# A change to a kernel

A Trainium2 kernel in raw Bass. Each change is traced through the code before it is run; then its result is given, and at the end why.

## The inputs

The reference program's inputs, by name, type and shape:

~~~text
x: float32 [6250, 256]
src: int32 [200000]
dst: int32 [200000]
edge_weight: float32 [200000]
L0_gnn_weight: float32 [256, 256]
L0_gnn_bias: float32 [256]
L0_mix_Wq: float32 [256, 256]
L0_mix_bq: float32 [256]
L0_mix_Wk: float32 [256, 256]
L0_mix_bk: float32 [256]
L0_mix_Wv: float32 [256, 256]
L0_mix_bv: float32 [256]
L0_mix_Wo: float32 [256, 256]
L0_mix_bo: float32 [256]
L0_mix_W1: float32 [256, 1024]
L0_mix_b1: float32 [1024]
L0_mix_W2: float32 [1024, 256]
L0_mix_b2: float32 [256]
L0_mix_ln1_g: float32 [256]
L0_mix_ln1_b: float32 [256]
L0_mix_ln2_g: float32 [256]
L0_mix_ln2_b: float32 [256]
L0_ffn_gamma: float32 [256]
L0_ffn_beta: float32 [256]
L0_ffn_Wr: float32 [256, 8]
L0_ffn_br: float32 [8]
L0_ffn_W1: float32 [8, 256, 512]
L0_ffn_b1: float32 [8, 512]
L0_ffn_W2: float32 [8, 512, 256]
L0_ffn_b2: float32 [8, 256]
~~~

## The kernel

This version passes the check below. Parts that the changes do not touch are left out, as marked.

~~~python
import concourse.bass as bass
from concourse import mybir
from contextlib import ExitStack
F32 = mybir.dt.float32
BF16 = mybir.dt.bfloat16
F16 = mybir.dt.float16
F32R = mybir.dt.float32r
I32 = mybir.dt.int32
I16 = mybir.dt.int16
U32 = mybir.dt.uint32
ALU = mybir.AluOpType
ACT = mybir.ActivationFunctionType
AX = mybir.AxisListType.X
ds = bass.ds
P = 128
N = 6250
NE = 200000
D = 256
KC = D // P
NH = 8
DH = D // NH
FF = 1024
FC = FF // P
E = 8
H = 512
HC = H // P
EPS = 1e-5
NB = -(-N // P)
LASTN = N - (NB - 1) * P
GB = 4
FULL = NB // GB
# ... lines 32 to 77 left out
ZEROS = 400
assert KP * RUN <= DUMP
# ... lines 80 to 85 stand in the diff
    return b * 5 // 6
def kv_at(s):
    return [b for b in range(NB) if kv_step(b) == s]
def local(g, s):
    return s - (BEGIN + g * EVERY)
TOPK = 2
PT = 2 * P
CAP = NB * P + PT
# ... lines 94 to 114 left out
def wait(eng, sem, value, passed=None):
# ... lines 116 to 119 left out
class Chain:
    def __init__(self, eng, sem, passed=None):
        self.eng, self.sem, self.base, self.off, self.k, self.passed = eng, sem, 0, 0, 0, passed
    def __call__(self, ins, apart=False):
        self.k += 1
        ins.then_inc(self.sem, 1)
        (wait_apart if apart else wait)(self.eng, self.sem, self.off + (self.base + self.k), self.passed)
# ... lines 127 to 157 left out
WHOLE = float(1 << 23)
def program(nc, x, src, dst, edge_weight, gnn_w, gnn_b, Wq, bq, Wk, bk, Wv, bv, Wo, bo,
# ... lines 160 to 166 stand in the diff
    with ctx:
        def sem(name):
            return ctx.enter_context(nc.semaphore(name))
        def alloc(stack, name, shape, dt=F32):
            return stack.enter_context(nc.sbuf_tensor(name, shape, dt))
# ... lines 172 to 175 left out
        b1_cols = alloc(ctx, "b1_cols", [P, E, HC])
        ps = [ctx.enter_context(nc.psum_tensor(f"ps{i}", [P, 512], F32)) for i in range(8)]
        early = ExitStack()
        wg_sb = alloc(early, "wg_sb", [P, KC, D])
        wkv_sb = alloc(early, "wkv_sb", [P, KC, 2 * D])
        wq_sb = alloc(early, "wq_sb", [P, KC, D])
        wo_sb = alloc(early, "wo_sb", [P, KC, D])
        w1_sb = alloc(early, "w1_sb", [P, KC, FF])
        w2_sb = alloc(early, "w2_sb", [P, FC, D])
        bkv_b = alloc(early, "bkv_b", [P, 2 * D])
        row_b = alloc(early, "row_b", [P, 7, D])
# ... lines 187 to 194 stand in the diff
        stats = alloc(early, "stats", [P, GB, 6])
        gmv = alloc(early, "gmv", [P, GB, 2])
        grs = alloc(early, "grs", [P, GB])
        fmv = alloc(early, "fmv", [P, GB, 2])
        frs = alloc(early, "frs", [P, GB])
# ... lines 200 to 209 left out
        before = alloc(sorting, "before", [P, DUP, DUP, CH], BF16)
        fresh = alloc(sorting, "fresh", [P, CH, NB + 1])
        k16 = alloc(sorting, "k16", [P, 2])
        zeros = alloc(sorting, "zeros", [P, ZEROS], BF16)
# ... lines 214 to 245 left out
        xn1 = alloc(sorting, "xn1", [P, GB, D])
        xnT1 = alloc(sorting, "xnT1", [P, KC, GB * P])
# ... lines 248 to 261 left out
        rows = [alloc(early, f"rows{h}", [P, HALF, D]) for h in range(ROWS)]
        hot = [alloc(early, f"hot{h}", [P, HALF, P]) for h in range(HOTS)]
# ... lines 264 to 275 stand in the diff
        tmp = qneg[:, :, :].rearrange("p c n -> p (c n)").rearrange("p (t d) -> p t d", d=D)
        fin = alloc(early, "fin", [P, GB, D])
        h1 = alloc(early, "h1", [P, GB, D])
        hT = xnT
        uT = alloc(early, "uT", [P, FC, GB * P])
# ... lines 281 to 283 left out
        vaug = h1[:, :, :].rearrange("p t d -> p (t d)")[:, 0:2 * KC * (P + 4)].rearrange("p (a c e) -> p a c e", a=2, c=KC)
        R = alloc(early, "R", [P, NB + 1, D])
# ... lines 286 to 338 left out
        xb = [work[:, 3 + k, :].rearrange("p (t d) -> p t d", d=D) for k in range(2)]
# ... lines 340 to 342 left out
        mixw_in = sem("mixw_in")
# ... lines 344 to 354 left out
        z_ready = sem("z_ready")
# ... lines 356 to 367 left out
        xn_done = sem("xn_done")
        tr_done = sem("tr_done")
        trc_done = sem("trc_done")
        kv_done = sem("kv_done")
# ... lines 372 to 385 left out
        kvbd_done = sem("kvbd_done")
        iota_done = sem("iota_done")
# ... lines 388 to 410 stand in the diff
        qphi_done = sem("qphi_done")
        att_done = sem("att_done")
        attn_done = sem("attn_done")
        wo_done = sem("wo_done")
        var1_done = sem("var1_done")
        std1_done = sem("std1_done")
        h1_done = sem("h1_done")
        trh_done = sem("trh_done")
        trhc_done = sem("trhc_done")
        ff1_done = sem("ff1_done")
        relu_done = sem("relu_done")
# ... lines 422 to 461 left out
        xb_in = [sem(f"xb_in{k}") for k in range(2)]
# ... lines 463 to 466 left out
        MIXW_DMAS = 18
        LATE_DMAS = 4
        SCAT_ALL = NQ * CH // STREAMS * 16
        STORES = 16 * (FULL + 1)
# ... lines 471 to 478 left out
        def blocks(g):
            return GB if g < FULL else 1
        def stores_before(g, k):
            return 16 * len(range(k, g + 1, 3))
        def sends_before(g, k):
            return sum(16 * TOPK * blocks(n) for n in range(k, g + 1, ZB))
# ... lines 485 to 488 left out
        def _(sp):
# ... lines 490 to 495 left out
            def load_x(to, g, nb, done):
                if nb == GB:
                    sp.dma_start(to[:, :, :], x[ds(g * (GB * P), GB * P), :].rearrange("(t p) d -> p t d", p=P)).then_inc(done, 16)
                else:
                    sp.dma_start(to[0:LASTN, 0, :], x[FULL * GB * P:N, :]).then_inc(done, 16)
            load_x(xin, 0, GB, x_in)
            for w, a in ((wg_sb[:, :, :], gnn_w), (wkv_sb[:, :, 0:D], Wk), (wkv_sb[:, :, D:2 * D], Wv),
                         (wq_sb[:, :, :], Wq), (wo_sb[:, :, :], Wo), (w1_sb[:, :, :], W1), (w2_sb[:, :, :], W2)):
                sp.dma_start(w, a.rearrange("(c p) n -> p c n", p=P)).then_inc(mixw_in, 16)
            for n, a in enumerate((bo, b2, ln1_g, ln1_b, ln2_g, ln2_b, gnn_b)):
                sp.dma_start(row_b[:, n, :], a.partition_broadcast(P)).then_inc(mixw_in, 16)
            sp.dma_start(bkv_b[:, 0:D], bk.partition_broadcast(P)).then_inc(mixw_in, 16)
            sp.dma_start(bkv_b[:, D:2 * D], bv.partition_broadcast(P)).then_inc(mixw_in, 16)
# ... lines 509 to 524 stand in the diff
            table = slots[0:NSLOT, :].rearrange("(g p) c -> p g c", p=P)
            def load_slots(w):
# ... lines 527 to 529 left out
                lo = FIRST if w == 0 else 0
# ... lines 531 to 556 stand in the diff
                sp.dma_start(br_b[:, :], br.partition_broadcast(P)).then_inc(late_in, 16)
# ... lines 558 to 560 left out
            def store_resid(g):
                row = g * (GB * P)
                sp.wait_ge(mix_done, g + 1)
                sp.dma_start(resid[row:row + blocks(g) * P, :].rearrange("(t p) d -> p t d", p=P),
                             fin[:, 0:blocks(g), :]).then_inc(resid_stored, 16)
# ... lines 566 to 588 stand in the diff
                    first_tail_loads()
            store_resid(FULL)
            def store_v(g):
                row = g * (GB * P)
                sp.wait_ge(v_done, g + 1)
                if g < FULL:
                    sp.dma_start(out[row:row + GB * P, :].rearrange("(t p) d -> p t d", p=P),
                                 y[g % 3][:, :, :]).then_inc(v_stored[g % 3], 16)
                else:
# ... lines 598 to 604 stand in the diff
                    sp.wait_ge(v_stored[g % 3], stores_before(g - 3, g % 3))
                    load_rows(y[g % 3], resid, g, y_in[g % 3])
            store_v(0)
            load_xb(2)
            sp.wait_ge(resid_stored, STORES)
# ... lines 610 to 617 left out
            def load_pair(i):
# ... lines 619 to 627 left out
                row = sp.value_load(row_i[0:1, i:i + 1], min_val=0, max_val=E * CAP)
                sp.dma_start(zt[i % RING][:, 0:width(i), :],
                             routed[ds(row, width(i) * P), :].rearrange("(t p) c -> p t c", p=P)).then_inc(zt_in[i % RING], 16)
# ... lines 631 to 646 left out
        def _(pool):
            seq = Chain(pool, pool_seq)
            pool.memset(zeros[:, :], 0.0).then_inc(z_ready, 1)
# ... lines 650 to 654 left out
            pool.iota(blank[:, :, :].rearrange("p t c -> p (t c)").bitcast(I16).rearrange("p (t c) -> p t c", c=RECW)[:, :, RECW - 1],
                      [[1, ZW0 // RECW]], base=0, channel_multiplier=0).then_inc(z_ready, 1)
# ... lines 657 to 702 left out
            pool.wait_ge(sup_stored, STORES)
# ... lines 704 to 773 left out
        def _(pe):
            pe.wait_ge(consts, 1)
            pe.wait_ge(z_ready, 1)
# ... lines 777 to 797 left out
            pe.matmul(counts, lhsT=zeros[:, 0:P], rhs=zeros[:, 0:NB * CH], start=False, stop=True).then_inc(tot_done, 1)
# ... lines 799 to 801 left out
            def transposes(nb, source, banks, done):
                for c in range(KC):
                    for j in range(nb):
                        last = pe.transpose(ps[banks[c]][:, j * P:(j + 1) * P], source[:, j, c * P:(c + 1) * P], ident[:, :])
                last.then_inc(done, 1)
# ... lines 807 to 847 left out
            def products(i, j):
                if j == 0:
                    pe.wait_ge(trc_done, i + 1)
# ... lines 851 to 856 left out
            def turn(i, nb):
                pe.wait_ge(xn_done, i + 1)
                if not (isinstance(i, int) and i == 0):
                    pe.wait_ge(trc_done, i)
# ... lines 861 to 876 left out
            pe.wait_ge(mixw_in, 16 * MIXW_DMAS)
# ... lines 878 to 887 left out
            def sum_half(s):
                h, o = s % ROWS, s % HOTS
                pe.wait_ge(hot_done, s + 1)
                for q in range(UNITS):
# ... lines 892 to 894 left out
                    for t in range(2):
# ... lines 896 to 914 stand in the diff
                n = P if b < NB - 1 else LASTN
# ... lines 916 to 918 left out
                                     rhs=vaug[0:n, b % 2, c, 0:P + 1], start=False, stop=False, skip_group_check=True)
# ... lines 920 to 929 stand in the diff
                T = nb * P
# ... lines 931 to 935 left out
                for hh in range(KC):
                    pe.matmul(ps[6 + hh][:, 0:T], lhsT=kvbd[:, hh, :], rhs=qphi[:, hh, 0:T], start=True, stop=True)
                    last = pe.matmul(ps[4 + hh][:, 0:T], lhsT=ksel[:, hh, :], rhs=qphi[:, hh, 0:T], start=True, stop=True)
# ... lines 939 to 946 left out
            def hidden(n, nb, chunks):
                T = nb * P
                if 0 in chunks:
                    pe.wait_ge(trhc_done, n + 1)
                for f in chunks:
                    if f >= 2:
                        pe.wait_ge(relu_done, n * FC + (f - 1))
                    for c in range(KC):
                        last = pe.matmul(ps[4 + f % 2][:, 0:T], lhsT=w1_sb[:, c, f * P:(f + 1) * P], rhs=hT[:, c, 0:T],
                                         start=(c == 0), stop=(c == KC - 1))
                    last.then_inc(ff1_done, 1)
            def contracted(n, j, nb):
                if j == 0:
                    pe.wait_ge(relu_done, n * FC + FC)
                for f in range(FC):
                    last = pe.matmul(ps[6 + j // 2][:, (j % 2) * D:(j % 2 + 1) * D], lhsT=uT[:, f, j * P:(j + 1) * P],
                                     rhs=w2_sb[:, f, :], start=(f == 0), stop=(f == FC - 1))
# ... lines 964 to 976 stand in the diff
                    accumulate(NB - 1)
                    pe.matmul(ps[7][:, 0:2 * (P + 4)], lhsT=ones[:, :], rhs=nought[:, 0:2 * (P + 4)],
# ... lines 979 to 1008 stand in the diff
                    for j in range(nb):
# ... lines 1010 to 1018 left out
            def ranked(g, nb):
                pe.wait_ge(mask_done, g + 1)
                row = either[:, 0:nb, :].rearrange("p t e -> p (t e)")
                pe.matmul(ps[7][:, 0:nb * E], lhsT=tri_l[:, :], rhs=row, start=True, stop=True)
                pe.matmul(ps[7][:, GB * E:(GB + nb) * E], lhsT=ones[:, :], rhs=row, start=True, stop=True).then_inc(rank_done, 1)
# ... lines 1024 to 1089 left out
        def _(act):
            act.wait_ge(z_ready, 2)
# ... lines 1092 to 1105 left out
            def copy_transposed(n, nb, banks, wait, to, done):
                T = nb * P
                act.wait_ge(wait, n + 1)
                for c in range(KC):
                    last = act.activation(to[:, c, 0:T], ps[banks[c]][:, 0:T], ACT.Copy)
                last.then_inc(done, 1)
# ... lines 1112 to 1128 left out
            def count(q):
                if not (isinstance(q, int) and q == 0):
                    act.wait_ge(t1v_done, q)
                act.activation(nrun[:, :, 1:NB + 1], tally[:, ds(q * CH, CH), :], ACT.Copy,
# ... lines 1133 to 1135 left out
            def take(i, j, nb):
# ... lines 1137 to 1140 left out
                if j == nb - 1:
                    act.wait_ge(sup_read, i * GB + nb)
                    act.dma_start(support[ds(i * (GB * P), nb * P), :].rearrange("(t p) d -> p t d", p=P),
                                  sup_sb[:, 0:nb, :]).then_inc(sup_stored, 16)
            def deviate(i, nb):
                act.wait_ge(x_in, i * 16 + 16)
                if not (isinstance(i, int) and i == 0):
                    act.wait_ge(tr_done, i)
                for j in range(nb):
                    last = act.activation(xn1[:, j, :], xin[:, j, :], ACT.Copy, accum_out=total[:, 0, j:j + 1])
                last.then_inc(moments_done, 1)
                act.wait_ge(moments_done, i * 3 + 1)
                act.activation(fmv[:, 0:nb, 0], total[:, 0, 0:nb], ACT.Copy, scale=1.0 / D)
                act.activation(less_mean[:, 0:nb], total[:, 0, 0:nb], ACT.Copy, scale=-1.0 / D).then_inc(moments_done, 1)
                act.wait_ge(moments_done, i * 3 + 2)
                for j in range(nb):
                    last = act.activation(xn1[:, j, :], xin[:, j, :], ACT.Square, bias=less_mean[:, j:j + 1],
# ... lines 1158 to 1160 left out
                act.activation(frs[:, 0:nb], total[:, 1, 0:nb], ACT.Sqrt, bias=eps_col[:, 0:1], scale=1.0 / D).then_inc(std_done, 1)
            def normalise(i, nb):
# ... lines 1163 to 1168 stand in the diff
            def pair(i, nb, nxt, kept):
                if not (isinstance(i, int) and i == 0):
# ... lines 1171 to 1179 left out
                if nxt:
                    normalise(i + 1, nxt)
# ... lines 1182 to 1187 stand in the diff
            deviate(0, GB)
            normalise(0, GB)
            copy_transposed(0, GB, (4, 7), tr_done, xnT1, trc_done)
# ... lines 1191 to 1204 left out
            def keys(b):
                if b >= 2:
                    act.wait_ge(acc_done, b - 1)
                act.wait_ge(kraw_done, b + 1)
# ... lines 1209 to 1215 stand in the diff
                if s + AHEAD_HOT < STEPS_G:
# ... lines 1217 to 1233 stand in the diff
                            act.activation(qneg[:, hh, 0:nb * P], qneg[:, hh, 0:nb * P], ACT.Exp).then_inc(qexp_done, 1)
# ... lines 1235 to 1242 stand in the diff
            def turned(g):
                T = blocks(g) * P
                act.wait_ge(zt_done, g + 1)
                for c in range(KC):
                    last = act.activation(zT[:, c, 0:T], ps[4 + c][:, 0:T], ACT.Copy)
                last.then_inc(ztc_done, 1)
            def deviation(g):
                nb = blocks(g)
                act.wait_ge(var_t, g + 1)
                act.activation(lrs[:, g % 2, 0:nb], lrs[:, g % 2, 0:nb], ACT.Sqrt).then_inc(std_t, 1)
            def odds(g):
                nb = blocks(g)
# ... lines 1255 to 1285 left out
            def take_up(i):
# ... lines 1287 to 1292 left out
                act.activation(w1_sel[q][:, :], w_all[:, ds(e, 1), 0, :].rearrange("p e n -> p (e n)"), ACT.Copy).then_inc(w1_done, 1)
# ... lines 1294 to 1313 left out
        def _(dve):
# ... lines 1315 to 1337 left out
            def flag(q, k, n, kept=False):
                if not kept:
                    dve.wait_ge(oh_read, n - 1)
                dve.tensor_tensor(out=flagged(q, k, kept),
                                  in0=bkt[:, ds(q * BATCH, BATCH)].rearrange("p (j c) -> p j c", c=CH)[:, :, None, :].to_broadcast([P, JT, NB, CH]),
                                  in1=iota_b[:, None, :, :].to_broadcast([P, JT, NB, CH]), op=ALU.is_equal).then_inc(oh_done, 1)
# ... lines 1344 to 1354 left out
            dve.tensor_tensor(out=gspan[:, 1, :], in0=gspan[:, 0, :], in1=gcount[:, :], op=ALU.subtract).then_inc(gspan_done, 1)
# ... lines 1356 to 1384 left out
            def position(q, k, kept):
# ... lines 1386 to 1389 left out
                dve.scalar_tensor_tensor(out=rank[:, :, :], in0=first[:, :, 0:NB].rearrange("p c b -> p b c"), scalar=float(RUN),
                                         in1=ps[1][:, 0:NB * CH].rearrange("p (b c) -> p b c", c=CH),
                                         op0=ALU.mult, op1=ALU.add).then_inc(t1v_done, 1)
# ... lines 1393 to 1403 left out
                seq(dve.scalar_tensor_tensor(out=low_b[:, :], in0=pos[:, :], scalar=float(HIGHS), in1=high_b[:, :],
                                             op0=ALU.add, op1=ALU.subtract))
            def spread_out(q, k):
# ... lines 1407 to 1409 left out
                seq(dve.tensor_tensor(out=place[:, :, :, :], in0=low3.to_broadcast([P, JT, RUN, CH]),
                                      in1=iota_r[:, None, :, :].to_broadcast([P, JT, RUN, CH]), op=ALU.is_equal))
                dve.tensor_tensor(out=piece[:, :, 0:KP, :], in0=high3.to_broadcast([P, JT, KP, CH]),
                                  in1=iota_k[:, None, :, :].to_broadcast([P, JT, KP, CH]), op=ALU.is_equal)
                dve.tensor_tensor(out=spread[:, :, :, :, :].rearrange("p j r f c -> p (j r) f c"),
                                  in0=place[:, :, :, :].rearrange("p j r c -> p (j r) c")[:, :, None, :].to_broadcast([P, JT * RUN, NF, CH]),
                                  in1=fields[:, ds(q * JT, JT), :, :].rearrange("p j f c -> p j (f c)")[:, :, None, :].to_broadcast([P, JT, RUN, NF * CH]),
                                  op=ALU.mult).then_inc(op_done, 1)
            def moments(source, nb, m, done):
                for j in range(nb):
                    last = dve.bn_stats(out=stats[:, j, :], in_=source[:, j, :])
                seq(last, apart=True)
                for j in range(nb):
                    last = dve.bn_aggr(out=m[:, j, :], in_=stats[:, j, :])
                last.then_inc(done, 1)
# ... lines 1425 to 1432 stand in the diff
                if not kept:
                    flag(i * 2 + 1, 1, i * 2 + (NQ + 1))
# ... lines 1435 to 1444 left out
            dve.wait_ge(mixw_in, 16 * MIXW_DMAS)
# ... lines 1446 to 1452 left out
            def close_keys():
                dve.wait_ge(kvacc_done, 1)
                for c in range(KC):
                    o = c * (P + 4)
                    seq(dve.tensor_copy(out=ksum[:, c:c + 1], in_=ps[7][:, o + P:o + P + 1]))
                    seq(dve.scalar_tensor_tensor(out=kvbd[:, c, :], in0=bkv_b[:, D + c * P:D + (c + 1) * P], scalar=ksum[:, c:c + 1],
                                                 in1=ps[7][:, o:o + P], op0=ALU.mult, op1=ALU.add))
# ... lines 1460 to 1463 left out
            def wide(row, nb):
                return row_b[:, row:row + 1, :].to_broadcast([P, nb, D])
# ... lines 1466 to 1487 left out
            def select(s):
# ... lines 1489 to 1492 left out
                dve.tensor_tensor(out=is_low[h][:, :, :], in0=iota_x[:, :, :],
                                  in1=t_low[a][:, None, col:col + HALF].to_broadcast([P, P, HALF]), op=ALU.is_equal).then_inc(is_low_done, 1)
            def carry_on(s):
# ... lines 1496 to 1498 left out
                for q in range(UNITS):
                    for t in range(2):
                        g = s * HALF + q * 2 + t
                        there = R[:, ds(where[q * 2 + t], 1), :].rearrange("p a d -> p (a d)")
                        if g:
                            dve.wait_ge(carried, g)
# ... lines 1505 to 1519 stand in the diff
            def phi(b):
                dve.wait_ge(kexp_done, b + 1)
                if b >= 2:
# ... lines 1523 to 1541 stand in the diff
                for hh in range(KC):
                    dve.tensor_scalar(out=qneg[:, hh, 0:T], in0=ps[4 + hh][:, 0:T], scalar1=bq_col[:, hh:hh + 1], scalar2=0.0,
                                      op0=ALU.add, op1=ALU.min).then_inc(qneg_done, 1)
                    last = dve.tensor_scalar(out=qphi[:, hh, 0:T], in0=ps[4 + hh][:, 0:T], scalar1=bq_col[:, hh:hh + 1], scalar2=0.0,
                                             op0=ALU.add, op1=ALU.max)
                seq(last)
                for hh in range(KC):
                    dve.wait_ge(qexp_done, n * KC + (hh + 1))
                    last = dve.tensor_tensor(out=qphi[:, hh, 0:T], in0=qphi[:, hh, 0:T], in1=qneg[:, hh, 0:T], op=ALU.add)
                last.then_inc(qphi_done, 1)
            def weigh_heads(n, nb, step):
                T = nb * P
                if step == 0:
                    dve.wait_ge(att_done, n + 1)
                    for hh in range(KC):
                        last = dve.tensor_scalar(out=attnT[:, hh, 0:T], in0=ps[4 + hh][:, 0:T], scalar1=1e-6, scalar2=None, op0=ALU.add)
                    seq(last)
                    dve.reciprocal(out=attnT[:, 0, 0:T], in_=attnT[:, 0, 0:T])
                else:
                    seq(dve.reciprocal(out=attnT[:, 1, 0:T], in_=attnT[:, 1, 0:T]))
                    for hh in range(KC):
                        last = dve.tensor_tensor(out=attnT[:, hh, 0:T], in0=ps[6 + hh][:, 0:T], in1=attnT[:, hh, 0:T], op=ALU.mult)
                    last.then_inc(attn_done, 1)
            def add_halves(nb, to, base, banks):
                for q in range(-(-nb // 2)):
                    w = min(2, nb - 2 * q)
                    last = dve.tensor_tensor(out=to[:, 2 * q:2 * q + w, :], in0=base[:, 2 * q:2 * q + w, :],
                                             in1=ps[banks + q][:, 0:w * D].rearrange("p (t d) -> p t d", d=D), op=ALU.add)
                return last
            def layer_norm(n, nb, t, m, r, std_ready, rows_gb, to):
                dve.wait_ge(std_ready, n + 1)
                seq(dve.reciprocal(out=r[:, 0:nb], in_=r[:, 0:nb]))
                for j in range(nb):
                    last = dve.scalar_tensor_tensor(out=t[:, j, :], in0=t[:, j, :], scalar=m[:, j, 0:1], in1=row_b[:, rows_gb[0], :],
                                                    op0=ALU.subtract, op1=ALU.mult)
                seq(last)
                for j in range(nb):
                    last = dve.scalar_tensor_tensor(out=to[:, j, :], in0=t[:, j, :], scalar=r[:, j:j + 1], in1=row_b[:, rows_gb[1], :],
                                                    op0=ALU.mult, op1=ALU.add)
                return last
            def finish(g, nb):
                seq(layer_norm(g, nb, fin, fmv, frs, std2_done, (4, 5), fin))
                dve.wait_ge(xf_in, g * 16 + 16)
                dve.tensor_tensor(out=fin[:, 0:nb, :], in0=fin[:, 0:nb, :], in1=xf[:, 0:nb, :], op=ALU.add).then_inc(mix_done, 1)
            for s in range(STREAMS):
                dve.wait_ge(scattered[s], SCAT_ALL)
            dve.wait_ge(sup_stored, STORES)
# ... lines 1589 to 1592 left out
            convert(0, FIRST)
# ... lines 1594 to 1600 stand in the diff
                last = dve.tensor_copy(out=dest_i[:, k * w:(k + 1) * w], in_=ps[k][:, 0:w])
            last.then_inc(dest_done, 1)
            dve.wait_ge(dest_done, 1)
            dve.wait_ge(r_zero, 16)
            select(2)
            for s in range(STEPS_G):
# ... lines 1607 to 1609 left out
                if s % WIN == 1 and s // WIN + 1 < NWIN:
# ... lines 1611 to 1618 stand in the diff
                for g in range(FULL + 1):
                    l, nb = local(g, s), blocks(g)
                    if l == 13:
# ... lines 1622 to 1624 left out
                        add_halves(nb, fin, h1, 6).then_inc(fin_read, 1)
# ... lines 1626 to 1640 stand in the diff
                        seq(add_halves(nb, tmp, xn, 4))
                        moments(tmp, nb, gmv, var1_done)
                    if l == 7:
                        layer_norm(g, nb, tmp, gmv, grs, std1_done, (2, 3), h1).then_inc(h1_done, 1)
                    if l == 9:
                        dve.wait_ge(trh_done, g + 1)
                        dve.tensor_tensor(out=h1[:, 0:nb, :], in0=h1[:, 0:nb, :], in1=wide(1, nb), op=ALU.add)
            def read(g):
                k, nb = g % 3, blocks(g)
                dve.wait_ge(xb_in[g % 2], 16 * (g // 2 + 1))
                dve.wait_ge(y_in[k], 16 * (g // 3 + 1))
                base = xb[g % 2]
                seq(dve.tensor_tensor(out=base[:, 0:nb, :], in0=R[:, g * GB:g * GB + nb, :], in1=base[:, 0:nb, :], op=ALU.add))
                dve.scalar_tensor_tensor(out=y[k][:, 0:nb, :], in0=base[:, 0:nb, :], scalar=0.0, in1=y[k][:, 0:nb, :],
                                         op0=ALU.max, op1=ALU.add).then_inc(v_done, 1)
            def spread_of(g):
                k, nb = g % 3, blocks(g)
# ... lines 1658 to 1660 left out
                seq(last, apart=True)
# ... lines 1662 to 1664 left out
                dve.tensor_scalar(out=lrs[:, g % 2, 0:nb], in0=lmv[:, g % 2, 0:nb, 1], scalar1=1.0 + EPS, scalar2=EPS * EPS,
                                  op0=ALU.mult, op1=ALU.add).then_inc(var_t, 1)
# ... lines 1667 to 1681 left out
            def prefer(n):
# ... lines 1683 to 1692 left out
                dve.tensor_tensor(out=gw[:, 0:nb, 0], in0=top[:, 0:nb, 1], in1=top[:, 0:nb, 0], op=ALU.subtract).then_inc(gap_done, 1)
# ... lines 1694 to 1804 left out
            def choose(i):
# ... lines 1806 to 1811 left out
                dve.tensor_copy(out=b1_sel[q][:, :], in_=b1_cols[:, ds(e, 1), :].rearrange("p e f -> p (e f)")).then_inc(picked, 1)
# ... lines 1813 to 1872 left out
~~~

## The check

Each version is built for the chip and then run in the instruction-level simulator with its race detector on. The run must end, and the outputs must be finite and agree with the reference within bounds. A version can fail by a data race, a semaphore race, a deadlock, NaN or inf, wrong values, a read of memory that it has not written, or a refusal by the build. The simulator fills memory that was never written with NaN and refuses most reads of bytes that still belong to an earlier tile. The race detector takes semaphore waits and drains, with what follows from them, as order. Queue order serves between TensorE's matmuls and transposes, except in the row-tile case below; on another engine it does not order a compute instruction's write after an earlier compute instruction's read, whatever the distance. It also counts as data races, when nothing orders them, two engines on one PSUM bank and 32-partition quadrant, reads included; two matmuls from different row tiles of one tiling mode into one bank and quadrant; and two Pool instructions in which different Q7 cores both read or both write the same 16 partitions, the cores being counted from each operand's start partition. A wait on an engine's compute instruction covers its earlier compute instructions. Most reads of SBUF or PSUM bytes last written under another tensor's name are refused, padding included.

## Change 1, to the kernel above

~~~diff
--- before.py
+++ after.py
@@ -80,6 +80,7 @@
 KV_LAST = (NB - 1) * 5 // 6
 BEGIN = KV_LAST + 2
 EVERY = 12
+CHUNKS = {8: range(0, 2), 9: range(2, 5), 10: range(5, FC)}
 LOADED = BEGIN + FULL * EVERY + 12
 assert BEGIN + FULL * EVERY + 16 < STEPS_G
 def kv_step(b):
@@ -160,7 +161,8 @@
             W1, b1, W2, b2, ln1_g, ln1_b, ln2_g, ln2_b, gamma, beta, Wr, br, eW1, eb1, eW2, eb2, out):
     support = nc.dram_tensor("support", (NB * P, D), F32).ap()
     slots = nc.dram_tensor("slots", (NSLOT + STREAMS * DUMP, RECW), BF16).ap()
-    xnb = nc.dram_tensor("xnb", (NB * P, D), F32).ap()
+    xnr = nc.dram_tensor("xnr", (NB * P, D), F32).ap()
+    xnt = nc.dram_tensor("xnt", ((FULL + 1) * P, KC * GB * P), F32).ap()
     resid = nc.dram_tensor("resid", (NB * P, D), F32).ap()
     routed = nc.dram_tensor("routed", (E * CAP + PT, ZW), F32).ap()
     ctx = ExitStack()
@@ -187,8 +189,6 @@
         bq_col = alloc(early, "bq_col", [P, KC])
         b1_col = alloc(early, "b1_col", [P, FC])
         blockones = alloc(early, "blockones", [P, P])
-        mv = alloc(early, "mv", [P, NB, 2])
-        rstd = alloc(early, "rstd", [P, NB])
         kvbd = alloc(early, "kvbd", [P, KC, P])
         ksum = alloc(early, "ksum", [P, KC])
         ksel = alloc(early, "ksel", [P, KC, P])
@@ -264,12 +264,13 @@
         is_low = [alloc(early, f"is_low{h}", [P, P, HALF], BF16) for h in range(2)]
         iota_x = alloc(early, "iota_x", [P, P, HALF], BF16)
         nought = alloc(early, "nought", [P, 2 * (P + 4)])
-        apart = alloc(early, "apart", [P, 432 - E * HC])
-        xa = alloc(early, "xa", [P, GB, D])
+        apart = alloc(early, "apart", [P, 432 - E * HC + 160])
+        qT = alloc(early, "qT", [P, KC, GB * P])
         xf = alloc(early, "xf", [P, GB, D])
         xn = alloc(early, "xn", [P, GB, D])
-        xb2 = alloc(early, "xb2", [P, GB, D])
+        kT1 = alloc(early, "kT1", [P, KC, GB * P])
         xnT = alloc(early, "xnT", [P, KC, GB * P])
+        kT = (xnT, kT1)
         qneg = alloc(early, "qneg", [P, KC, GB * P])
         qphi = alloc(early, "qphi", [P, KC, GB * P])
         attnT = xnT
@@ -388,23 +389,19 @@
         flags_done = sem("flags_done")
         flags_summed = sem("flags_summed")
         dest_done = sem("dest_done")
-        xa_in = sem("xa_in")
+        kt_in = [sem(f"kt_in{k}") for k in range(2)]
+        qt_in = sem("qt_in")
+        xn_in = sem("xn_in")
+        xnr_stored = sem("xnr_stored")
+        xnt_stored = sem("xnt_stored")
         xf_in = sem("xf_in")
         conv_done = sem("conv_done")
         is_low_done = sem("is_low_done")
         hot_done = sem("hot_done")
-        kxn_done = sem("kxn_done")
-        ktr_done = sem("ktr_done")
-        ktrc_done = sem("ktrc_done")
         scale_done = sem("scale_done")
         summed = sem("summed")
         carried = sem("carried")
         r_zero = sem("r_zero")
-        xn2_done = sem("xn2_done")
-        xnb_ready = sem("xnb_ready")
-        xnb_stored = sem("xnb_stored")
-        tr2_done = sem("tr2_done")
-        trc2_done = sem("trc2_done")
         q_done = sem("q_done")
         qneg_done = sem("qneg_done")
         qexp_done = sem("qexp_done")
@@ -509,16 +506,28 @@
             with nc.allow_non_contiguous_dma(reason="bias columns, a few kilobytes"):
                 sp.dma_start(bq_col[:, :], bq.rearrange("(c p) -> p c", p=P)).then_inc(mixw_in, 16)
                 sp.dma_start(b1_col[:, :], b1.rearrange("(c p) -> p c", p=P)).then_inc(mixw_in, 16)
+            def keep_rows(g, nb):
+                sp.dma_start(xnr[ds(g * (GB * P), nb * P), :].rearrange("(t p) d -> p t d", p=P),
+                             xn1[:, 0:nb, :]).then_inc(xnr_stored, 16)
+            def keep_turned(g):
+                sp.wait_ge(trc_done, g + 1)
+                sp.dma_start(xnt[ds(g * P, P), :], xnT1[:, :, :].rearrange("p c n -> p (c n)")).then_inc(xnt_stored, 16)
             with sp.Fori(1, FULL) as g:
                 sp.wait_ge(xn_done, g)
                 load_x(xin, g, GB, x_in)
+                keep_rows(g - 1, GB)
+                keep_turned(g - 1)
             sp.wait_ge(xn_done, FULL)
             load_x(xin, FULL, 1, x_in)
+            keep_rows(FULL - 1, GB)
+            keep_turned(FULL - 1)
+            sp.wait_ge(xn_done, FULL + 1)
+            keep_rows(FULL, 1)
+            keep_turned(FULL)
             sp.wait_ge(op_done, KEPT)
             sp.wait_ge(oh_read, NQ + KEPT)
-            sp.wait_ge(z_ready, 1)
-            sp.dma_start(R[:, :, :].rearrange("p a d -> p (a d)").bitcast(BF16).rearrange("p (a w) -> p a w", w=ZEROS),
-                         zeros[:, None, :].to_broadcast([P, (NB + 1) * D * 2 // ZEROS, ZEROS])).then_inc(r_zero, 16)
+            sp.wait_ge(mixw_in, 16 * MIXW_DMAS)
+            sp.dma_start(R[:, :, :], row_b[:, 6:7, :].to_broadcast([P, NB + 1, D])).then_inc(r_zero, 16)
             for s in range(STREAMS):
                 sp.wait_ge(scattered[s], SCAT_ALL)
             sp.wait_ge(sup_stored, STORES)
@@ -531,26 +540,33 @@
                 sp.dma_start(raws[w % 2][:, lo:n, :], table[:, w * WT + lo:w * WT + n, :]).then_inc(raw_in[w % 2], 16)
             sp.dma_start(raws[0][:, 0:FIRST, :], table[:, 0:FIRST, :]).then_inc(first_in, 16)
             load_slots(0)
-            load_x(xa, 0, GB, xa_in)
+            sp.wait_ge(xnt_stored, STORES)
+            sp.wait_ge(xnr_stored, STORES)
+            def load_turned(to, g, done):
+                T = blocks(g) * P
+                sp.dma_start(to[:, :, 0:T], xnt[g * P:(g + 1) * P, :].rearrange("p (c n) -> p c n", c=KC)[:, :, 0:T]).then_inc(done, 16)
+            load_turned(kT[0], 0, kt_in[0])
+            load_turned(kT[1], 1, kt_in[1])
             load_slots(1)
-            load_x(xf, 0, GB, xf_in)
+            load_turned(qT, 0, qt_in)
             with nc.allow_non_contiguous_dma(reason="bias columns, a few kilobytes"):
                 for e in range(E):
                     sp.dma_start(b1_cols[:, e, :], eb1[e, :].rearrange("(f p) -> p f", p=P)).then_inc(cols_in, 16)
             def load_rows(to, a, g, done):
                 row = g * (GB * P)
                 sp.dma_start(to[:, 0:blocks(g), :], a[row:row + blocks(g) * P, :].rearrange("(t p) d -> p t d", p=P)).then_inc(done, 16)
+            load_rows(xn, xnr, 0, xn_in)
+            load_x(xf, 0, GB, xf_in)
             def load_expert(e):
                 for n, (w, chunks) in enumerate(((eW1, KC), (eW2, HC))):
                     sp.dma_start(w_all[:, e, n, :].rearrange("p (c n) -> p c n", c=chunks),
                                  w[e, :, :].rearrange("(c p) n -> p c n", p=P)).then_inc(weights_in, 16)
             def first_tail_loads():
                 sp.wait_ge(ff2_done, FULL + 1)
-                sp.wait_ge(xnb_stored, STORES)
                 sp.wait_ge(resid_stored, 16 * FULL)
                 for g in range(3):
                     if g < 2:
-                        load_rows(xb[g], xnb, g, xb_in[g])
+                        load_rows(xb[g], xnr, g, xb_in[g])
                     load_rows(y[g], resid, g, y_in[g])
                 for k, a in enumerate((gamma, beta)):
                     sp.dma_start(lrow_b[:, k, :], a.partition_broadcast(P)).then_inc(late_in, 16)
@@ -566,23 +582,19 @@
             for s in range(STEPS_G + 2):
                 for b in kv_at(s):
                     g = b // GB + 1
-                    if b % GB == 0 and g <= FULL:
-                        sp.wait_ge(kxn_done, g)
-                        load_x(xa, g, blocks(g), xa_in)
-                    if b % GB == 0 and g == FULL + 1:
-                        sp.wait_ge(kxn_done, g)
-                        load_x(xa, 0, GB, xa_in)
+                    if b % GB == 0 and 2 <= g <= FULL:
+                        sp.wait_ge(kv_done, (g - 1) * GB)
+                        load_turned(kT[g % 2], g, kt_in[g % 2])
                 if s % WIN == 2 and s // WIN + 2 < NWIN:
                     load_slots(s // WIN + 2)
                 for g in range(FULL + 1):
-                    if local(g, s) == -1:
-                        row = g * (GB * P)
-                        sp.wait_ge(xnb_ready, g + 1)
-                        sp.dma_start(xnb[row:row + blocks(g) * P, :].rearrange("(t p) d -> p t d", p=P),
-                                     xb2[:, 0:blocks(g), :]).then_inc(xnb_stored, 16)
-                        if g < FULL:
-                            load_x(xa, g + 1, blocks(g + 1), xa_in)
-                    if local(g, s) == 18 and g < FULL:
+                    if local(g, s) == 2 and g < FULL:
+                        sp.wait_ge(q_done, g + 1)
+                        load_turned(qT, g + 1, qt_in)
+                    if local(g, s) == 7 and g < FULL:
+                        sp.wait_ge(var1_done, g + 1)
+                        load_rows(xn, xnr, g + 1, xn_in)
+                    if local(g, s) == 21 and g < FULL:
                         store_resid(g)
                         load_x(xf, g + 1, blocks(g + 1), xf_in)
                 if s == LOADED + 1:
@@ -598,7 +610,7 @@
                     sp.dma_start(out[row:N, :], y[g % 3][0:LASTN, 0, :]).then_inc(v_stored[g % 3], 16)
             def load_xb(g):
                 if g <= FULL:
-                    load_rows(xb[g % 2], xnb, g, xb_in[g % 2])
+                    load_rows(xb[g % 2], xnr, g, xb_in[g % 2])
             def load_y(g):
                 if g <= FULL:
                     sp.wait_ge(z_done, g - 2)
@@ -896,19 +908,14 @@
                         last = pe.matmul(ps[q][:, t * D:(t + 1) * D], lhsT=hot[o][:, q * 2 + t, :], rhs=rows[h][:, q * 2 + t, :],
                                          start=True, stop=True)
                     last.then_inc(summed, 1)
-            def turn_keys(g):
-                pe.wait_ge(kxn_done, g + 1)
-                if g:
-                    pe.wait_ge(ktrc_done, g)
-                transposes(blocks(g), xn, (4, 5), ktr_done)
             def key_value(b):
                 g, j = b // GB, b % GB
-                pe.wait_ge(ktrc_done, g + 1)
+                pe.wait_ge(kt_in[g % 2], (g // 2 + 1) * 16)
                 if b:
                     pe.wait_ge(kraw_done, b)
                     pe.wait_ge(v_read, b)
                 for c in range(KC):
-                    last = pe.matmul(ps[6][:, :], lhsT=xnT[:, c, j * P:(j + 1) * P], rhs=wkv_sb[:, c, :],
+                    last = pe.matmul(ps[6][:, :], lhsT=kT[g % 2][:, c, j * P:(j + 1) * P], rhs=wkv_sb[:, c, :],
                                      start=(c == 0), stop=(c == KC - 1))
                 last.then_inc(kv_done, 1)
             def accumulate(b):
@@ -920,10 +927,12 @@
                 last.then_inc(acc_done, 1)
             def query(n, nb):
                 T = nb * P
-                pe.wait_ge(trc2_done, n + 1)
+                pe.wait_ge(qt_in, n * 16 + 16)
+                if n:
+                    pe.wait_ge(relu_done, n * FC)
                 for hh in range(KC):
                     for c in range(KC):
-                        last = pe.matmul(ps[4 + hh][:, 0:T], lhsT=wq_sb[:, c, hh * P:(hh + 1) * P], rhs=xnT[:, c, 0:T],
+                        last = pe.matmul(ps[4 + hh][:, 0:T], lhsT=wq_sb[:, c, hh * P:(hh + 1) * P], rhs=qT[:, c, 0:T],
                                          start=(c == 0), stop=(c == KC - 1))
                 last.then_inc(q_done, 1)
             def attention(n, nb, prev):
@@ -964,13 +973,17 @@
                 if j == nb - 1:
                     last.then_inc(ff2_done, 1)
             pe.matmul(ps[7][:, 0:2 * (P + 4)], lhsT=ones[:, :], rhs=nought[:, 0:2 * (P + 4)], start=True, stop=False)
-            turn_keys(0)
             for s in range(STEPS_G):
+                for g in range(FULL + 1):
+                    l, nb = local(g, s), blocks(g)
+                    if l == 1:
+                        query(g, nb)
+                    if l == 8:
+                        pe.wait_ge(h1_done, g + 1)
+                        transposes(nb, h1, (6, 7), trh_done)
                 sum_half(s)
                 for b in kv_at(s):
                     key_value(b)
-                    if b % GB == GB - 1:
-                        turn_keys(b // GB + 1)
                     if b:
                         accumulate(b - 1)
                 if s == KV_LAST + 1:
@@ -979,30 +992,18 @@
                               start=False, stop=True).then_inc(kvacc_done, 1)
                 for g in range(FULL + 1):
                     l, nb = local(g, s), blocks(g)
-                    if l == 9 or l == 10:
-                        hidden(g, nb, range((l - 9) * 4, (l - 8) * 4))
+                    if l in CHUNKS:
+                        hidden(g, nb, CHUNKS[l])
                     if l == 11:
                         for j in range(min(2, nb)):
                             contracted(g, j, nb)
                     if l == 12:
                         for j in range(2, nb):
                             contracted(g, j, nb)
-                    if l == -1:
-                        pe.wait_ge(xn2_done, g + 1)
-                        if g:
-                            pe.wait_ge(relu_done, g * FC)
-                        else:
-                            pe.wait_ge(ktrc_done, FULL + 1)
-                        transposes(nb, xn, (4, 5), tr2_done)
-                    if l == 0:
-                        query(g, nb)
                     if l == 2:
                         attention(g, nb, g)
                     if l == 5:
                         projected(g, nb)
-                    if l == 8:
-                        pe.wait_ge(h1_done, g + 1)
-                        transposes(nb, h1, (6, 7), trh_done)
             def turned(g, nb):
                 pe.wait_ge(z_done, g + 1)
                 for c in range(KC):
@@ -1163,6 +1164,7 @@
                 act.wait_ge(scale_done, i + 1)
                 if not (isinstance(i, int) and i == 0):
                     act.wait_ge(tr_done, i)
+                    act.wait_ge(xnr_stored, i * 16)
                 for j in range(nb):
                     last = act.activation(xn1[:, j, :], xin[:, j, :], ACT.Identity, bias=shift1[:, j:j + 1], scale=frs[:, j:j + 1])
                 last.then_inc(xn_done, 1)
@@ -1182,6 +1184,7 @@
                 if nb or nxt:
                     count(i * 2 + 2)
                 if nxt:
+                    act.wait_ge(xnt_stored, i * 16 + 16)
                     copy_transposed(i + 1, nxt, (4, 7), tr_done, xnT1, trc_done)
                     take(i + 1, 0, nxt)
             count(0)
@@ -1209,7 +1212,6 @@
                 act.activation(vaug[:, b % 2, :, 0:P], ps[6][:, D:2 * D].rearrange("p (c e) -> p c e", c=KC), ACT.Copy).then_inc(v_read, 1)
                 act.activation(kneg[:, b % 2, :], kraw[:, b % 2, :], ACT.Exp)
                 act.activation(krelu[:, b % 2, :], kraw[:, b % 2, :], ACT.Relu).then_inc(kexp_done, 1)
-            copy_transposed(0, GB, (4, 5), ktr_done, xnT, ktrc_done)
             for s in range(AHEAD_HOT):
                 weigh_edges(s)
             for s in range(STEPS_G):
@@ -1217,17 +1219,15 @@
                     weigh_edges(s + AHEAD_HOT)
                 for b in kv_at(s):
                     keys(b)
-                    if b % GB == GB - 1:
-                        copy_transposed(b // GB + 1, blocks(b // GB + 1), (4, 5), ktr_done, xnT, ktrc_done)
                 for g in range(FULL + 1):
                     l, nb = local(g, s), blocks(g)
-                    if l == 9 or l == 10:
-                        for f in range((l - 9) * 4, (l - 8) * 4):
+                    if l == 8:
+                        copy_transposed(g, nb, (6, 7), trh_done, hT, trhc_done)
+                    if l in CHUNKS:
+                        for f in CHUNKS[l]:
                             act.wait_ge(ff1_done, g * FC + (f + 1))
                             act.activation(uT[:, f, 0:nb * P], ps[4 + f % 2][:, 0:nb * P], ACT.Relu,
                                            bias=b1_col[:, f:f + 1]).then_inc(relu_done, 1)
-                    if l == -1:
-                        copy_transposed(g, nb, (4, 5), tr2_done, xnT, trc2_done)
                     if l == 1:
                         for hh in range(KC):
                             act.wait_ge(qneg_done, g * KC + (hh + 1))
@@ -1235,8 +1235,6 @@
                     if l == 6:
                         act.wait_ge(var1_done, g + 1)
                         act.activation(grs[:, 0:nb], gmv[:, 0:nb, 1], ACT.Sqrt, bias=eps_col[:, 0:1]).then_inc(std1_done, 1)
-                    if l == 8:
-                        copy_transposed(g, nb, (6, 7), trh_done, hT, trhc_done)
                     if l == 14:
                         act.wait_ge(var2_done, g + 1)
                         act.activation(frs[:, 0:nb], fmv[:, 0:nb, 1], ACT.Sqrt, bias=eps_col[:, 0:1]).then_inc(std2_done, 1)
@@ -1425,8 +1423,6 @@
             def normalise(i, nb):
                 dve.wait_ge(std_done, i + 1)
                 seq(dve.reciprocal(out=frs[:, 0:nb], in_=frs[:, 0:nb]))
-                dve.tensor_copy(out=mv[:, ds(i * GB, nb), 0], in_=fmv[:, 0:nb, 0])
-                dve.tensor_copy(out=rstd[:, ds(i * GB, nb)], in_=frs[:, 0:nb])
                 dve.scalar_tensor_tensor(out=shift1[:, 0:nb], in0=fmv[:, 0:nb, 0], scalar=-1.0, in1=frs[:, 0:nb],
                                          op0=ALU.mult, op1=ALU.mult).then_inc(scale_done, 1)
             def pair(i, nb, nxt, kept):
@@ -1505,15 +1501,6 @@
                         if t == 0:
                             dve.wait_ge(summed, s * UNITS + q + 1)
                         dve.tensor_tensor(out=there, in0=there, in1=ps[q][:, t * D:(t + 1) * D], op=ALU.add).then_inc(carried, 1)
-            def widen_keys(g):
-                dve.wait_ge(xa_in, g * 16 + 16)
-                if g:
-                    dve.wait_ge(ktr_done, g)
-                for j in range(blocks(g)):
-                    b = g * GB + j
-                    last = dve.tensor_scalar(out=xn[:, j, :], in0=xa[:, j, :], scalar1=mv[:, b, 0:1], scalar2=rstd[:, b:b + 1],
-                                             op0=ALU.subtract, op1=ALU.mult)
-                last.then_inc(kxn_done, 1)
             def keys(b):
                 dve.wait_ge(kv_done, b + 1)
                 dve.tensor_tensor(out=kraw[:, b % 2, :], in0=ps[6][:, 0:D], in1=bkv_b[:, 0:D], op=ALU.add).then_inc(kraw_done, 1)
@@ -1523,19 +1510,6 @@
                     dve.wait_ge(acc_done, b - 1)
                 dve.scalar_tensor_tensor(out=kphi[:, b % 2, :], in0=kneg[:, b % 2, :], scalar=1.0, in1=krelu[:, b % 2, :],
                                          op0=ALU.min, op1=ALU.add).then_inc(kphi_done, 1)
-            def widen(n, nb):
-                dve.wait_ge(xa_in, (FULL + 1 + n) * 16 + 16)
-                if n == 0:
-                    dve.wait_ge(ktr_done, FULL + 1)
-                for j in range(nb):
-                    b = n * GB + j
-                    last = dve.tensor_scalar(out=xn[:, j, :], in0=xa[:, j, :], scalar1=mv[:, b, 0:1], scalar2=rstd[:, b:b + 1],
-                                             op0=ALU.subtract, op1=ALU.mult)
-                last.then_inc(xn2_done, 1)
-                dve.wait_ge(xn2_done, n + 1)
-                if n:
-                    dve.wait_ge(xnb_stored, n * 16)
-                dve.tensor_tensor(out=xb2[:, 0:nb, :], in0=xn[:, 0:nb, :], in1=wide(6, nb), op=ALU.add).then_inc(xnb_ready, 1)
             def queries(n, nb):
                 T = nb * P
                 dve.wait_ge(q_done, n + 1)
@@ -1594,7 +1568,6 @@
             dve.tensor_scalar(out=gflags[0:NB, :], in0=iota_g[0:NB, :], scalar1=gcol[0:NB, 0:1],
                               scalar2=None, op0=ALU.is_ge).then_inc(flags_done, 1)
             dve.memset(vaug[:, :, :, P:P + 1], 1.0)
-            widen_keys(0)
             dve.wait_ge(flags_summed, 1)
             for k in range(NPART):
                 w = NG // NPART
@@ -1611,8 +1584,6 @@
                     convert(s // WIN + 1)
                 for b in kv_at(s):
                     keys(b)
-                    if b % GB == 0 and b // GB < FULL:
-                        widen_keys(b // GB + 1)
                     phi(b)
                 if s == KV_LAST + 1:
                     close_keys()
@@ -1626,15 +1597,14 @@
                     if l == 14:
                         dve.wait_ge(fin_read, g + 1)
                         moments(fin, nb, fmv, var2_done)
-                    if l == (17 if g < FULL else 16):
+                    if l == (20 if g < FULL else 16):
                         finish(g, nb)
-                    if l == -2:
-                        widen(g, nb)
                     if l == 1:
                         queries(g, nb)
                     if l in (3, 4):
                         weigh_heads(g, nb, l - 3)
                     if l == 5:
+                        dve.wait_ge(xn_in, g * 16 + 16)
                         seq(dve.tensor_tensor(out=xn[:, 0:nb, :], in0=xn[:, 0:nb, :], in1=wide(0, nb), op=ALU.add))
                     if l == 6:
                         dve.wait_ge(wo_done, g + 1)
~~~

### Trace

1. Hunks in order.
- `CHUNKS` splits the hidden layer over l = 8, 9, 10.
- DRAM `xnb` becomes `xnr` and `xnt`.
- `mv`, `rstd`, `xa`, `xb2` go; `qT`, `kT1`, a larger `apart` and the tuple `kT = (xnT, kT1)` come.
- Semaphores `kt_in`, `qt_in`, `xn_in`, `xnr_stored`, `xnt_stored` replace the `kxn`/`ktr`/`xn2`/`tr2`/`xnb` ones.
- SP: `keep_rows` stores `xn1`, `keep_turned` stores `xnT1`; `R` is filled from `row_b` row 6.
- SP: preloads and step loads read the stored tensors; the tail reads `xnr`.
- PE: the key and query transposes go; `query` moves to l = 1 and, with the l = 8 transposes, ahead of `sum_half`.
- ACT: waits on the stores in `normalise` and `pair`; key and query copies go; the l = 8 copy moves ahead.
- DVE: `widen_keys` and `widen` go; `finish` moves to l = 20; l = 5 waits on `xn_in`.

2. Sizes. N = 6250 gives NB = 49, FULL = 12, LASTN = 106, and STORES = 16·13 = 208. `qT` and `kT1` are 4096 bytes per partition each, as were `xa` and `xb2`. `mv` and `rstd` freed 392 + 196 = 588 bytes, and `apart` grew by 640. These sizes differ by only 52 bytes; the whole total cannot be formed from the printed lines.

3. Do the stores deadlock with the ACT waits? In the loop, g = 1 waits `xn_done` 1, loads x group 1, stores rows 0, waits `trc_done` 1, stores turned 0. ACT supplies `xn_done` 1 and `trc_done` 1 through `normalise(0)` and `copy_transposed(0, ...)` without needing a store. For i = 0, `copy_transposed(1)` waits `xnt_stored` 16, posted by turned 0. The middle trip g = 6 has the same shape. The last group is stored after `xn_done` 13 and `trc_done` 13; both semaphores reach 208. No cycle appears.

4. `xnT1` reuse: its writer `copy_transposed(i + 1)` is preceded by `act.wait_ge(xnt_stored, i * 16 + 16)`, meaning all i+1 stores so far. That is the full count for stores 0..i, so this reuse is ordered. The last store sends all 512 columns although only 128 are new; the others were written by group 11, so they are initialised.

5. `xn1` reuse. Readers are the PE transposes and now the DMA `xn1[:, 0:nb, :]` in `keep_rows`. Which instructions write `xn1`? `normalise` does, and it gains `act.wait_ge(xnr_stored, i * 16)`. `deviate` also does: `act.activation(xn1[:, j, :], xin[:, j, :], ACT.Copy, accum_out=...)`, and again with `ACT.Square`. It uses `xn1` as a scratch output. Its printed waits before the first write are `x_in >= i*16+16` and `tr_done >= i`, and the diff adds nothing there.

6. Run i = 1. SP sees `xn_done` 1, issues the load of x group 1, then issues `keep_rows(0)`. `deviate(1)` may start once `x_in` reaches 32 and `tr_done` reaches 1. The load was issued before the row store, and neither semaphore says anything about that store finishing reading. The first ACT wait that covers row store 0 is in `normalise(1)`: `xnr_stored >= 16`. `normalise(1)` needs `scale_done` 2, which rests on the deviation `deviate(1)` computes, so `deviate(1)` comes before that wait.

7. Could something else order it? The wait in `normalise(0)` is absent for i = 0. For i = 6, `normalise(5)` waited 80, covering stores 0..4; `deviate(6)` overwrites rows that store 5 reads. `xnt_stored` counts another DMA: even when ACT has seen turned store i, the Trainium skill's DMA page says completion is not FIFO per issuing engine, and that each DMA's own full completion count is the signal. Several lines of `pair` are left out, but the only increment of `xnr_stored` is in `keep_rows`, and its only waits are in `normalise` and SP's much later `sp.wait_ge(xnr_stored, STORES)`. An old semaphore in an unseen line likely does not carry that completion to ACT before `deviate(i)`. The store of `xn1` and the scratch write of `deviate` are therefore unordered, for every i from 1 to 12. The stored rows could also receive raw x or squares.

8. Key loads. `kT[0]` and `kT[1]` are preloaded with groups 0 and 1 after both store semaphores reach 208. At b = 4, g = 2, SP waits `kv_done >= 4`, so group 0's matmuls are finished before `xnT` is overwritten. PE waits `kt_in[0] >= 32` for group 2. At b = 44, g = 12 waits `kv_done >= 44`. Each buffer has its own semaphore, and each reload follows use of the previous load.

9. Query. `qT` is reloaded at l = 2 after `q_done >= g + 1`; PE waits `qt_in >= n*16+16`. Banks 4 and 5 were last used by the previous group's hidden layer; `relu_done >= n*FC` covers ACT's reads. The removed `trc2_done` and `ktrc_done` waits protected transposes that are gone.

10. `xn` and `xf`. DVE l = 5 waits `xn_in`; the reload at l = 7 waits `var1_done`, which follows `seq(add_halves(nb, tmp, xn, 4))`, the last read. `finish` at l = 20 precedes the store at l = 21, which waits `mix_done` before `xf` is reloaded. Both are closed.

11. Hidden chunks 0..1, 2..4, 5..7 cover all eight f in order on PE and ACT. At l = 8 ACT copies `hT` first and `hidden` waits `trhc_done`, so the order matches. `R` starts as the bias row, replacing the bias sum formerly kept in `xb2`; SP waits `mixw_in` first.

12. Weighing. Steps 5 to 7 give a fault certain on every schedule: an ACT write to `xn1` in `deviate(i)` has no order with the DMA read issued by `keep_rows(i - 1)`. It arises in the first phase, before the later reordered steps matter. Wrong values would be only a consequence. The forecast is a data race on `xn1`.

Verdict before the run: it fails with a data race (chance of passing: 4 in 100).

### Result

The version failed with a data race.

~~~text
RaceCondition: Single-core race (core 0)
WRITE(xn1) without proper synchronization with prior op READ(xn1) that updates xnr_stored to 16, but this WRITE only waited on xnr_stored >= 0. The prior op is SDMA packets on HWDGE queue of SP (qSPDynamicHW) engines 0,1,2,3,4,5,6,7,8,9,10,11,12,13,14,15 (#26 on engine 0).
Prior Instruction I-99 :  SP DMACopy out=[dt.float32@xnr_set:R[SP_tmp_97][[256, 128], [32768, 4], [1, 256]], R64[SP_bcreg1_lo:SP_bcreg1_hi]] in=[dt.float32@xn1_set:[[1024, 128], [256, 4], [1, 256]], R64[SP_bcreg1_lo:SP_bcreg1_hi]] queue=qSPDynamicHW mode=Copy oob_is_err=True cce_op=AluOpType.bypass single_packet=False ant_dge_precooked=True  update:S[xnr_stored]+=16
Current Instruction I-19073 : ACT Activation wait:S[tr_done]>=1 out=[dt.float32@xn1_set:[[1024, 128], [1, 256]], dt.float32@total_set:[[8, 128], [1, 1]]] in=[dt.float32@xin_set:[[1024, 128], [1, 256]], 0, 1, 0] func=ActivationFunctionType.Copy 
~~~

## Trying a fix

Steps 5 to 7 found it. I-19073 is the `ACT.Copy` scratch write of `deviate`, under `tr_done` >= 1; I-99 is the row store reading `xn1`. The message's `xnr_stored` >= 0 shows no count taken. A repair must take stores 0..i-1 before `deviate(i)` writes.

~~~diff
--- before.py
+++ after.py
@@ -1148,4 +1148,5 @@
                 if not (isinstance(i, int) and i == 0):
                     act.wait_ge(tr_done, i)
+                    act.wait_ge(xnr_stored, i * 16)
                 for j in range(nb):
                     last = act.activation(xn1[:, j, :], xin[:, j, :], ACT.Copy, accum_out=total[:, 0, j:j + 1])
~~~

Before `deviate(i)` writes, exactly i row stores can have been issued, so 16·i means all have landed. SP needs only `xn_done` i and earlier turned copies to issue store i-1, so no cycle arises. The old wait in `normalise` becomes redundant. The remaining risk is that the last stores are still reading `xn1` or `xnT1` when later tensors, perhaps on the same bytes, are written; the left-out allocations hide that. Chance of passing: 64 in 100.

The patched version passed the check.

The run confirms that the added wait removes the race and that no other fault the check looks for remains; the patched version was not run on a chip. The patch cures the fault. It gives up the overlap of row store i-1 with the scratch passes of `deviate(i)`. The wait kept in `normalise` adds nothing. The forecast's risk over later tensors rested on left-out allocations and did not show.

## Why change 1 failed

The rule that decides the case is that a later writer on another engine needs a wait that shows the DMA's read to be over. The DMA's own full completion count shows it. So does the full count of a later DMA whose packets follow on every ring that the first one uses, because within one ring a later packet's write comes after an earlier packet's read. No printed wait ahead of `deviate(i)` is of either kind for row store i-1: the load that `x_in` counts is issued before that store, and the last printed `xnt_stored` wait before `deviate(i)` counts turned stores up to i-2, which are issued before it too. Before the change, no printed line read `xn1` by DMA, and `act.wait_ge(tr_done, i)` ahead of the writes points to the PE transposes as its readers.

A chip is exposed too: none of the waits ahead of the scratch write covers the row store, so `xnr` could receive scratch values (not run).

The trace in hindsight. Step 5 decided it by asking which instructions write `xn1` and finding the scratch output of `deviate`; step 6 ran i = 1, the message's own trip.

Step 7 reached the right conclusion, but its argument against `xnt_stored` is too strict. That completion is not FIFO does not bar a later DMA's full count as proof of the earlier reads on the same rings. What rules `xnt_stored` out is that turned store i-1, the one issued after row store i-1, is waited for only after `normalise(i)`, and so after `deviate(i)`. Step 7 also met left-out lines of `pair`, but `xnr_stored` is a new name, so every use of it is in the diff. The patched version, which differs from the failing one only by one added wait, supports the closings of steps 3, 4 and 8 to 11 in the simulator.

To carry over. When a change adds a DMA that reads a buffer, list every instruction that writes it, scratch outputs of accumulating activations included, and see that a wait covering the DMA's read stands before the first of them that can follow it. The DMA's own full completion count is the plain choice; a later DMA's full count serves too where its packets follow on every ring that the first one uses.
